# A change to a kernel

A Trainium2 kernel in raw Bass. Each change is traced through the code before it is run; then its result is given, and at the end why.

## The inputs

The reference program's inputs, by name, type and shape:

~~~text
x: float32 [1250, 512]
src: int32 [20000]
dst: int32 [20000]
edge_attr_4: float32 [20000, 4]
L0_gnn_W: float32 [512, 512]
L0_gnn_W_edge: float32 [4, 512]
L0_gnn_att_src: float32 [4, 128]
L0_gnn_att_dst: float32 [4, 128]
L0_gnn_att_edge: float32 [4, 128]
L0_gnn_bias: float32 [512]
L0_gnn_gamma: float32 [512]
L0_gnn_beta: float32 [512]
L0_mix_Wq: float32 [512, 512]
L0_mix_bq: float32 [512]
L0_mix_Wk: float32 [512, 512]
L0_mix_bk: float32 [512]
L0_mix_Wv: float32 [512, 512]
L0_mix_bv: float32 [512]
L0_mix_Wo: float32 [512, 512]
L0_mix_bo: float32 [512]
L0_ffn_rc_w1: float32 [512, 512, 3]
L0_ffn_rc_b1: float32 [512]
L0_ffn_rc_w2: float32 [10, 512, 3]
L0_ffn_rc_b2: float32 [10]
L0_ffn_sh_w1: float32 [256, 512, 9]
L0_ffn_sh_b1: float32 [256]
L0_ffn_sh_w2: float32 [512, 256, 1]
L0_ffn_sh_b2: float32 [512]
L0_ffn_e_w1: float32 [10, 512, 256]
L0_ffn_e_b1: float32 [10, 256]
L0_ffn_e_w2: float32 [10, 256, 512]
L0_ffn_e_b2: float32 [10, 512]
L0_ffn_ln_g: float32 [512]
L0_ffn_ln_b: float32 [512]
~~~

## The kernel

This version passes the check below. Parts that the changes do not touch are left out, as marked.

~~~python
from contextlib import ExitStack
import concourse.bass as bass
from concourse import mybir
F32 = mybir.dt.float32
F32R = mybir.dt.float32r
I32 = mybir.dt.int32
ALU = mybir.AluOpType
ACT = mybir.ActivationFunctionType
AX = mybir.AxisListType
P = 128
N = 1250
D = 512
KT = D // P
NT = -(-N // P)
NP = NT * P
LAST = N - (NT - 1) * P
SPANS = [(0, 512), (512, 512), (1024, N - 1024)]
FULL_SPANS = [(0, 512), (512, 512), (1024, NP - 1024)]
# ... lines 19 to 26 left out
XE, HID = 10, 256
HT = HID // P
RC_TAPS, SH_TAPS = 3, 9
PAD = SH_TAPS // 2
# ... lines 31 to 33 left out
SS = 4
# ... lines 35 to 39 left out
        self.eng, self.sem, self.done = eng, sem, 0
# ... lines 41 to 44 left out
def rows(t):
    return P if t < NT - 1 else LAST
def layer(nc, a, out):
# ... lines 48 to 55 left out
    with ctx:
        def keep(name, shape, dt=F32):
            return ctx.enter_context(nc.sbuf_tensor(name, shape, dt))
        ident = keep("ident", [P, P])
        ones = keep("ones", [P, P])
        x1 = keep("x1", [P, NT, D])
# ... lines 62 to 65 left out
        def gkeep(name, shape, dt=F32):
            return gat.enter_context(nc.sbuf_tensor(name, shape, dt))
# ... lines 68 to 72 left out
        before = gkeep("before", [P, P])
        mix = ExitStack()
        ctx.enter_context(mix)
        def mkeep(name, shape, dt=F32):
            return mix.enter_context(nc.sbuf_tensor(name, shape, dt))
# ... lines 78 to 80 left out
        with ExitStack() as s:
            def sb(name, shape, dt=F32):
                return s.enter_context(nc.sbuf_tensor(name, shape, dt))
            semaphores = []
            def sem(name):
                semaphores.append(nc.alloc_semaphore(name))
                return semaphores[-1]
# ... lines 88 to 102 left out
            row = sb("row", [P, 2, D + GH])
# ... lines 104 to 143 left out
            with nc.Block() as block:
                @block.sync
                def _(sp):
                    sp.dma_start(x1[:, 0:NT - 1, :], a["x"][0:(NT - 1) * P, :].rearrange("(t p) d -> p t d", p=P)).then_inc(s_x, 16)
                    sp.wait_ge(s_zero, 1)
                    sp.dma_start(x1[0:LAST, NT - 1, :], a["x"][(NT - 1) * P:N, :]).then_inc(s_x, 16)
                    sp.dma_start(w_gat[:], a["gat_w"].rearrange("(k p) o -> p k o", p=P)).then_inc(s_w, 16)
                    sp.dma_start(att[:, 0, :], a["att_src"].rearrange("h c -> (h c)").partition_broadcast(P)).then_inc(s_w, 16)
                    sp.dma_start(att[:, 1, :], a["att_dst"].rearrange("h c -> (h c)").partition_broadcast(P)).then_inc(s_w, 16)
# ... lines 153 to 157 left out
                    sp.dma_start(b_v[:], a["bv"].partition_broadcast(P)).then_inc(s_wq, 16)
# ... lines 159 to 162 left out
                    sp.dma_start(att_edge[:], a["att_edge"].rearrange("h c -> (h c)").partition_broadcast(P)).then_inc(s_in, 16)
# ... lines 164 to 176 left out
                def _(pool):
                    step = Steps(pool, s_p)
                    pool.memset(x1[:, NT - 1, :], 0.0).then_inc(s_zero, 1)
# ... lines 180 to 192 left out
                def _(dve):
# ... lines 194 to 213 left out
                    for t in range(NT):
                        if t >= 2:
                            dve.wait_ge(s_tr, t - 1)
                        dve.tensor_scalar(xn[:, t % 2, :], x1[:, t, :], mv[:, t, 0:1], rstd[:, t:t + 1],
                                          ALU.subtract, ALU.mult).then_inc(s_xn, 1)
# ... lines 219 to 256 left out
                    for m in range(KT):
                        for j, (at, n) in enumerate(FULL_SPANS):
# ... lines 259 to 262 left out
                            dve.tensor_tensor(q_t[:, m, at:at + n], q_t[:, m, at:at + n], ksum[:, i % 2, 0:n],
                                              ALU.mult).then_inc(s_ks_out, 1)
# ... lines 265 to 346 left out
        class Attention:
            def __init__(self, s, phase):
                def sb(name, shape, dt=F32):
                    return s.enter_context(nc.sbuf_tensor(f"{name}_{phase}", shape, dt))
                def psum(name):
                    return s.enter_context(nc.psum_tensor(f"{name}_{phase}", [P, 512], F32))
                def sem(name):
                    return s.enter_context(nc.semaphore(f"{name}_{phase}"))
# ... lines 355 to 391 left out
            def tile_logits(self, pe, made, i):
                t, j = TILES[i]
                at, n = SPANS[j]
# ... lines 395 to 400 left out
            def max_row(self, pe, made, j):
                at, n = FULL_SPANS[j]
# ... lines 403 to 409 left out
            def score(self, pe, h, b, u):
                j, m = UNITS[u]
                at, n = FULL_SPANS[j]
# ... lines 413 to 465 left out
            def finish(self, dve, h, b, j, pair):
                at, n = FULL_SPANS[j]
# ... lines 468 to 471 left out
                dve.tensor_tensor(att_out[b * MD:(b + 1) * MD, bass.ds(pair, 1), at:at + n], self.raw[0:MD, r, 0:n],
                                  self.inv[:, r, 0:n], ALU.mult).then_inc(self.s_att, 1)
# ... lines 474 to 494 left out
            def row(self, act, made, b, j):
                at, n = FULL_SPANS[j]
                act.wait_ge(self.s_row, made * 3 + (j + 1))
                act.copy(q_now[b][MD:MD + 1, at:at + n], self.logits_nm[0:1, 0:n]).then_inc(self.s_rowc, 1)
# ... lines 499 to 502 left out
            def copy_sums(self, act, h, b, j):
                n = FULL_SPANS[j][1]
# ... lines 505 to 507 left out
            def act_unit(self, act, p, b, u):
                h = p * 2 + b
                j, m = UNITS[u]
                n = FULL_SPANS[j][1]
# ... lines 512 to 514 left out
                act.activation(self.prob[0:rows(m), u % 3, 0:n], self.logits_mn[u % 2][0:rows(m), 0:n],
# ... lines 516 to 551 left out
        with ExitStack() as s:
            def sb(name, shape, dt=F32):
                return s.enter_context(nc.sbuf_tensor(name, shape, dt))
            def sem(name):
                return s.enter_context(nc.semaphore(name))
# ... lines 557 to 571 left out
            s_lg = sem("logits_ready")
# ... lines 573 to 576 left out
            with nc.Block() as block:
                @block.sync
                def _(sp):
                    def load(k, c):
                        sp.dma_start(targets[k][:], a["dst_row"][bass.ds(c * P, P)].partition_broadcast(P)).then_inc(s_row[k], 16)
# ... lines 582 to 587 left out
                def _(pool):
                    def copy_index(k, c):
                        pool.tensor_copy(src_now[k][:], idx_i[:, bass.ds(c, 1), 0]).then_inc(s_idx, 1)
                    def gather(k):
                        pool.indirect_dma_start(source_now[k][:], None, source_table,
                                                bass.IndirectOffsetOnAxis(ap=src_now[k][:], axis=0)).then_inc(s_got[k], 16)
                    def store(k):
                        pool.indirect_dma_start(max_table, bass.IndirectOffsetOnAxis(ap=key_now[k][:], axis=0),
# ... lines 596 to 623 left out
                def _(dve):
                    def first_edges(p, i):
# ... lines 626 to 628 left out
                        dve.tensor_scalar(other[k][:], targets[k][:], dst_f[:, bass.ds(c, 1)], NEG, ALU.not_equal, ALU.mult)
                        dve.scalar_tensor_tensor(out=scratch_f[k][:], in0=targets[k][:], scalar=dst_f[:, bass.ds(c, 1)], in1=before[:],
                                                 op0=ALU.is_equal, op1=ALU.mult, accum_out=earlier[k][:]).then_inc(s_first, 1)
                    def logits(p, i):
                        dve.wait_ge(s_got[i % GS], (p * (PAIR // GS) + i // GS) * 16 + 16)
                        dve.tensor_tensor(logit_now[i % SS][:], source_now[i % GS][:], logit[:, bass.ds(p * PAIR + i, 1), :],
                                          ALU.add).then_inc(s_lg, 1)
                    def maxima(p, i):
# ... lines 637 to 641 left out
                        dve.scalar_tensor_tensor(out=key_now[k][:], in0=earlier[k][:], scalar=SKIP,
                                                 in1=key[:, bass.ds(c, 1)], op0=ALU.mult, op1=ALU.add)
                        dve.scalar_tensor_tensor(out=row_idx[:, bass.ds(c, 1)], in0=earlier[k][:], scalar=SKIP,
                                                 in1=dst_f[:, bass.ds(c, 1)], op0=ALU.mult, op1=ALU.add)
# ... lines 646 to 659 left out
                def _(act):
                    def keep_logits(p, i):
                        act.wait_ge(s_lg, p * PAIR + (i + 1))
                        act.copy(logit[:, bass.ds(p * PAIR + i, 1), :], logit_now[i % SS][:]).then_inc(s_lc, 1)
# ... lines 664 to 669 left out
                def _(pe):
                    def spread_logits(p, i):
                        c, k = p * PAIR + i, i % SS
                        pe.wait_ge(s_lg, c + 1)
                        pe.wait_ge(s_mx, p * PAIR + max(i - 1, 0))
                        for h in range(GH):
                            ins = pe.matmul(spread[i % 2][:, h, :], logit_now[k][:, h:h + 1].broadcast_to([P, P]), ident[:],
# ... lines 677 to 683 left out
        with ExitStack() as s:
            def sb(name, shape, dt=F32):
                return s.enter_context(nc.sbuf_tensor(name, shape, dt))
            def sem(name):
                return s.enter_context(nc.semaphore(name))
# ... lines 689 to 699 left out
            with nc.Block() as block:
# ... lines 701 to 720 left out
                def _(dve):
# ... lines 722 to 729 left out
                    dve.scalar_tensor_tensor(out=target[:, :, GH:2 * GH], in0=node_max[:], scalar=SLOPE, in1=node_max[:],
                                             op0=ALU.mult, op1=ALU.max).then_inc(s_tg, 1)
        with ExitStack() as s:
            def sb(name, shape, dt=F32):
                return s.enter_context(nc.sbuf_tensor(name, shape, dt))
            def sem(name):
                return s.enter_context(nc.semaphore(name))
# ... lines 737 to 758 left out
            s_add = [sem(f"sums_{k}_added") for k in range(SS)]
            with nc.Block() as block:
                @block.sync
                def _(sp):
                    def load(k, c):
                        sp.dma_start(targets[k][:], a["dst_row"][bass.ds(c * P, P)].partition_broadcast(P)).then_inc(s_row[k], 16)
# ... lines 765 to 768 left out
                def _(pool):
                    def copy_indices(k, c):
                        pool.tensor_copy(idx_now[k][:], idx_i[:, bass.ds(c, 1), :]).then_inc(s_idx, 1)
                    def gather(k):
                        pool.indirect_dma_start(target_now[k][:], None, target_table,
                                                bass.IndirectOffsetOnAxis(ap=idx_now[k][:, 1:2], axis=0)).then_inc(s_got[k], 16)
                        pool.indirect_dma_start(feat[k][:], None, feature_table,
                                                bass.IndirectOffsetOnAxis(ap=idx_now[k][:, 0:1], axis=0)).then_inc(s_got[k], 16)
                    def add(k):
                        pool.indirect_dma_start(sums_table[k], bass.IndirectOffsetOnAxis(ap=row_now[k][:], axis=0),
                                                summed_sb[k][:], None, bounds_check=NP - 1, oob_is_err=False,
                                                compute_op=ALU.add).then_inc(s_add[k], 16)
# ... lines 781 to 804 left out
                    for k in range(SS):
                        pool.wait_ge(s_add[k], 16 * CH // SS)
                @block.vector
                def _(dve):
                    def exponents(p, i):
                        c, k, g = p * PAIR + i, i % SS, i % GS
                        dve.wait_ge(s_row[k], (p * (PAIR // SS) + i // SS) * 16 + 16)
                        dve.tensor_scalar(same[k][:], targets[k][:], dst_f[:, bass.ds(c, 1)], None, ALU.is_equal).then_inc(s_same, 1)
                        dve.wait_ge(s_got[g], (p * (PAIR // GS) + i // GS) * 32 + (GOT + 32))
                        dve.tensor_tensor(expo[k][:], logit[:, bass.ds(c, 1), :], target_now[g][:, 0:GH], ALU.add).then_inc(s_ch, 1)
                        dve.wait_ge(s_ch, c * 3 + 1)
                        dve.scalar_tensor_tensor(out=expo[k][:], in0=expo[k][:], scalar=SLOPE, in1=expo[k][:],
                                                 op0=ALU.mult, op1=ALU.max).then_inc(s_ch, 1)
                        dve.wait_ge(s_ch, c * 3 + 2)
                        dve.tensor_tensor(expo[k][:], expo[k][:], target_now[g][:, GH:2 * GH], ALU.subtract).then_inc(s_ch, 1)
                    def messages(p, i):
# ... lines 821 to 823 left out
                        dve.tensor_tensor(f, f, weight[i % SS][:].unsqueeze(2).broadcast_to([P, GH, GC]), ALU.mult).then_inc(s_msg, 1)
                    def weight_sums(p, i):
                        c, k = p * PAIR + i, i % SS
                        dve.wait_ge(s_add[k], (p * (PAIR // SS) + i // SS) * 16)
                        dve.tensor_copy(row_now[k][:], row_idx[:, bass.ds(c, 1)])
# ... lines 829 to 840 left out
                def _(act):
                    def copy_sums(p, i):
                        c, k, turn = p * PAIR + i, i % SS, p * (PAIR // SS) + i // SS
                        act.wait_ge(s_add[k], turn * 16)
# ... lines 845 to 870 left out
        with ExitStack() as s:
            def sb(name, shape, dt=F32):
                return s.enter_context(nc.sbuf_tensor(name, shape, dt))
            def sem(name):
                return s.enter_context(nc.semaphore(name))
# ... lines 876 to 882 left out
            with nc.Block() as block:
                @block.sync
                def _(sp):
                    sp.dma_start(w_o[:], a["wo_t"].rearrange("(k p) o -> p k o", p=P)).then_inc(s_w, 16)
                    sp.dma_start(b_o[:], a["bo"].partition_broadcast(P)).then_inc(s_w, 16)
# ... lines 888 to 898 left out
                def _(dve):
                    dve.wait_ge(s_w, 32)
                    for t in range(NT):
                        dve.tensor_tensor(x1[:, t, :], x1[:, t, :], b_o[:], ALU.add).then_inc(s_b, 1)
                    for t in range(NT):
                        dve.wait_ge(s_b, t + 1)
                        dve.wait_ge(s_m, t + 1)
                        dve.tensor_tensor(x1[:, t, :], x1[:, t, :], ps[t % 2][:], ALU.add).then_inc(s_x, 1)
        mix.close()
        gat.close()
        with ExitStack() as s:
            def sb(name, shape, dt=F32):
                return s.enter_context(nc.sbuf_tensor(name, shape, dt))
            def sem(name):
                return s.enter_context(nc.semaphore(name))
# ... lines 914 to 935 left out
            with nc.Block() as block:
                @block.sync
                def _(sp):
                    for t in range(NT):
# ... lines 940 to 944 left out
                        if t == 0:
                            for dst, name in ((bias, "gat_bias"), (gamma, "gamma"), (beta, "beta")):
                                sp.dma_start(dst[:], a[name].partition_broadcast(P)).then_inc(s_c, 16)
                @block.vector
                def _(dve):
                    step = Steps(dve, s_d)
                    dve.memset(eps_bn[:], BN_EPS).then_inc(s_eps, 1)
                    for t in range(NT):
# ... lines 953 to 961 left out
                        step(dve.tensor_tensor(f, f, weight[:, b, :].unsqueeze(2).broadcast_to([P, GH, GC]), ALU.mult))
# ... lines 963 to 968 left out
                    for t in range(NT):
                        dve.scalar_tensor_tensor(out=node[:, t, :], in0=mean_ps[:], scalar=-1.0 / N, in1=node[:, t, :],
                                                 op0=ALU.mult, op1=ALU.add).then_inc(s_node, 1)
                    dve.wait_ge(s_dev, 1)
                    step(dve.reciprocal(scale[:], scale[:]))
                    step(dve.tensor_tensor(scale[:], scale[:], gamma[:], ALU.mult))
                    for t in range(NT):
                        dve.wait_ge(s_sq, t + 1)
                        step(dve.tensor_tensor(node[:, t, :], node[:, t, :], scale[:], ALU.mult))
                        step(dve.tensor_tensor(node[:, t, :], node[:, t, :], beta[:], ALU.add))
                        dve.tensor_tensor(x1[:, t, :], x1[:, t, :], node[:, t, :], ALU.add)
                @block.tensor
                def _(pe):
                    for t in range(NT):
                        pe.wait_ge(s_free, t + 1)
                        ins = pe.matmul(mean_ps[:], ones[0:rows(t), :], node[0:rows(t), t, :], start=(t == 0), stop=(t == NT - 1))
                    ins.then_inc(s_mean, 1)
                    for t in range(NT):
                        pe.wait_ge(s_sq, t + 1)
                        pe.matmul(var_ps[:], ones[0:rows(t), :], square[0:rows(t), t % 2, :], start=(t == 0),
# ... lines 989 to 999 left out
        with ExitStack() as s:
            def sb(name, shape, dt=F32):
                return s.enter_context(nc.sbuf_tensor(name, shape, dt))
            def sem(name):
                return s.enter_context(nc.semaphore(name))
            HALO = NP + 2 * PAD
# ... lines 1006 to 1012 stand in the diff
            w_f32 = [sb(f"w_f32_{b}", [P, 2 * EW]) for b in range(2)]
            w_split = [[sb(f"w_{part}_{b}", [P, 2 * EW], F32R) for part in ("hi", "lo")] for b in range(2)]
            rc_b1 = sb("rc_b1", [P, KT])
            rc_b2 = sb("rc_b2", [P, XE])
            sh_b1 = sb("sh_b1", [P, HT])
# ... lines 1018 to 1033 stand in the diff
            negative = rc_act[:, 1 + HT, 0:1024].rearrange("p (b n) -> p b n", b=2)
            stats = sb("f_stats", [P, 6])
            mv = sb("f_mv", [P, NT, 2])
            std = sb("f_std", [P, NT])
            rstd = sb("f_rstd", [P, NT])
            up = [s.enter_context(nc.psum_tensor(f"up{b}", [P, 512], F32)) for b in range(6)]
            down = [s.enter_context(nc.psum_tensor(f"down{b}", [P, 512], F32)) for b in range(2)]
            s_cw = [sem(f"conv_weights_{b}_loaded") for b in range(2)]
            s_chi = sem("conv_weights_high_ready")
            s_clo = sem("conv_weights_low_ready")
            s_bias = sem("biases_loaded")
            s_exp = [sem(f"expert_{b}_loaded") for b in range(2)]
# ... lines 1046 to 1051 stand in the diff
            s_yn = sem("yn_ready")
            s_tr = sem("yn_transposed")
            s_yh = sem("yn_t_high_ready")
            s_yt = sem("yn_t_low_ready")
            s_part = sem("conv_portion_used")
            s_unit = sem("hidden_unit_ready")
            s_act = sem("hidden_unit_activated")
# ... lines 1059 to 1063 left out
            s_lg = sem("router_logits_ready")
# ... lines 1065 to 1070 left out
            s_dn = sem("token_tile_ready")
            s_add = sem("token_tile_added")
# ... lines 1073 to 1075 left out
            PORTIONS = [("rc_w1", m, 0) for m in range(KT)] + [("sh_w1", m, 3 * r) for m in range(HT) for r in range(3)]
            NPOR = len(PORTIONS)
            CONV = (KT + HT) * 3
            EU = HT * 3
# ... lines 1080 to 1084 left out
            def conv_view(w):
                return w[:, 0:CW].rearrange("p (j k o) -> p j k o", j=RC_TAPS, k=KT)
            def layer_view(w, j):
                return w[:, j * EW:(j + 1) * EW].rearrange("p (k o) -> p k o", k=KT if j == 0 else HT)
            with nc.Block() as block:
                @block.sync
                def _(sp):
                    def portion(n):
                        name, m, tap = PORTIONS[n]
                        sp.dma_start(conv_view(w_f32[n % 2]), a[name][m, tap:tap + RC_TAPS].rearrange("j (k p) o -> p j k o", p=P)).then_inc(s_cw[n % 2], 16)
                    for n in range(2):
                        portion(n)
# ... lines 1097 to 1108 stand in the diff
                        portion(n)
                    def expert(b, e):
                        sp.dma_start(layer_view(w_f32[b], 0), a["e_w1"][bass.ds(e, 1), :, :].rearrange("e (k p) o -> p (e k) o", p=P)).then_inc(s_exp[b], 16)
                        sp.dma_start(layer_view(w_f32[b], 1), a["e_w2"][bass.ds(e, 1), :, :].rearrange("e (k p) o -> p (e k) o", p=P)).then_inc(s_exp[b], 16)
                        sp.dma_start(e_b1[b][:], a["e_b1_cols"][bass.ds(e, 1), :, :].rearrange("e p k -> p (e k)")).then_inc(s_exp[b], 16)
                    for b in range(2):
                        sp.wait_ge(s_clo, NPOR - 1 + b)
                        expert(b, b)
                    with sp.Fori(1, XE // 2) as u:
                        for b in range(2):
                            sp.wait_ge(s_elo[0], u * 2 + (b - 1))
                            sp.wait_ge(s_elo[1], u * 2 + (b - 1))
                            sp.wait_ge(s_h, u * (2 * EU) + (b - 1) * EU)
                            expert(b, u * 2 + b)
                    for t in range(NT):
                        sp.wait_ge(s_out, t + 1)
                        sp.dma_start(out[t * P:t * P + rows(t), :], yn[0:rows(t), t, :]).then_inc(s_st, 16)
# ... lines 1126 to 1131 stand in the diff
                    def split_product(bank, terms, start=True, stop=True):
                        passes = [(w[i], x[j]) for w, x in terms for i, j in ((0, 0), (0, 1), (1, 0))]
                        for n, (w, x) in enumerate(passes):
                            ins = pe.matmul(bank, w, x, start=start and n == 0, stop=stop and n == len(passes) - 1)
                        return ins
                    for t in range(NT):
                        pe.wait_ge(s_yn, t + 1)
                        if t >= 2:
                            pe.wait_ge(s_yt, t - 1)
                        for k in range(KT):
                            ins = pe.transpose(down[t % 2][:, k * P:(k + 1) * P], yn[:, t, k * P:(k + 1) * P], ident[:])
# ... lines 1143 to 1146 left out
                    for n, (name, m, tap) in enumerate(PORTIONS):
# ... lines 1148 to 1153 left out
                        for j, (at, width) in enumerate(SPANS):
# ... lines 1155 to 1157 left out
                            for i in range(RC_TAPS):
                                col = at + PAD - (RC_TAPS if router else SH_TAPS) // 2 + tap + i
                                for k in range(KT):
                                    terms.append(((hi[:, i, k, :], lo[:, i, k, :]),
                                                  (yn_t[0][:, k, col:col + width], yn_t[1][:, k, col:col + width])))
                            ins = split_product(up[3 * (output % 2) + j][:, 0:width], terms, begin, end)
                            if end:
                                ins.then_inc(s_unit, 1)
                            elif j == 2:
# ... lines 1167 to 1182 stand in the diff
                        hi, lo = (layer_view(w, 0) for w in w_split[b])
                        for i in range(EU):
                            m, (at, n) = i // 3, SPANS[i % 3]
                            if isinstance(e, int) and e == 0:
                                pe.wait_ge(s_act, CONV - EU + i + 1)
                            else:
                                pe.wait_ge(s_low, e * EU + (i + 1 - EU))
                            split_product(up[i][:, 0:n], [((hi[:, k, m * P:(m + 1) * P], lo[:, k, m * P:(m + 1) * P]),
                                                           (yn_t[0][:, k, PAD + at:PAD + at + n], yn_t[1][:, k, PAD + at:PAD + at + n]))
                                                          for k in range(KT)]).then_inc(s_unit, 1)
                    def second_layer(b, e):
                        pe.wait_ge(s_ehi[1], e + 1)
                        pe.wait_ge(s_elo[1], e + 1)
                        pe.wait_ge(s_hh, e * EU + EU)
                        pe.wait_ge(s_h, e * EU + EU)
                        hi, lo = (layer_view(w, 1) for w in w_split[b])
                        h_hi, h_lo = h_act[b]
                        for t in range(NT):
                            n = rows(t)
                            pe.wait_ge(s_add, e * NT + (NT + t - 1))
                            split_product(down[t % 2][0:n, :], [((h_hi[:, k, t * P:t * P + n], h_lo[:, k, t * P:t * P + n]),
                                                                 (hi[:, k, :], lo[:, k, :])) for k in range(HT)]).then_inc(s_dn, 1)
                    first_layer(0, 0)
                    pe.wait_ge(s_gate, 1)
                    for q in range(3):
                        if q == 2:
                            pe.wait_ge(s_gtc, 1)
                        for t in range(4 * q, min(4 * q + 4, NT)):
                            ins = pe.transpose(down[q % 2][0:XE + 1, (t % 4) * P:(t % 4 + 1) * P], gates[:, t, :], ident[:])
# ... lines 1212 to 1214 left out
                    for t in range(NT):
                        if t >= 2:
                            pe.wait_ge(s_add, t - 1)
                        n = rows(t)
                        for k in range(HT):
                            pe.matmul(down[t % 2][0:n, :], sh_act[:, k, t * P:t * P + n], sh_w2[:, k, :], start=(k == 0), stop=False)
                        pe.matmul(down[t % 2][0:n, :], gates_t[:, t * P:t * P + n], out_bias[:], start=False, stop=True).then_inc(s_dn, 1)
                    with pe.Fori(0, XE // 2 - 1) as u:
# ... lines 1223 to 1226 left out
                    first_layer(1, XE - 1)
                    second_layer(0, XE - 2)
                    second_layer(1, XE - 1)
                @block.scalar
                def _(act):
# ... lines 1232 to 1242 left out
                    def split_expert(b, e, turn, j):
# ... lines 1244 to 1246 left out
                        elif j == 0:
                            act.wait_ge(s_unit, e * EU + (CONV - EU))
                        else:
                            act.wait_ge(s_dn, e * NT)
                        act.copy(w_split[b][0][:, j * EW:(j + 1) * EW], w_f32[b][:, j * EW:(j + 1) * EW]).then_inc(s_ehi[j], 1)
                    act.wait_ge(s_stat, 1)
                    act.activation(std[:], mv[:, :, 1], ACT.Sqrt, bias=eps_ln[:]).then_inc(s_std, 1)
                    split_conv(0)
                    split_conv(1)
                    act.wait_ge(s_zero, 3)
                    for t in range(NT):
                        n = rows(t)
# ... lines 1259 to 1265 stand in the diff
                        if router or tap == SH_TAPS - 3:
                            for j, (at, width) in enumerate(SPANS):
                                act.wait_ge(s_unit, i + 1)
                                bank = up[3 * ((m if router else KT + m) % 2) + j][:, 0:width]
                                if router:
                                    act.activation(rc_act[:, m, PAD + at:PAD + at + width], bank, ACT.Gelu,
                                                   bias=rc_b1[:, m:m + 1]).then_inc(s_act, 1)
                                else:
                                    act.activation(sh_act[:, m, at:at + width], bank, ACT.Silu,
# ... lines 1275 to 1285 left out
                    def hidden(b, e):
                        for i in range(EU + 2):
                            if i < EU:
                                m, n = i // 3, SPANS[i % 3][1]
                                need(act, s_h, e * EU + (i - 2))
                                act.wait_ge(s_unit, e * EU + (CONV + i + 1))
                                act.activation(hidden_f32[:, i % 3, 0:n], up[i][:, 0:n], ACT.Relu,
                                               bias=e_b1[b][:, m:m + 1]).then_inc(s_act, 1)
                            if 0 <= i - 1 < EU:
                                n = SPANS[(i - 1) % 3][1]
                                act.wait_ge(s_low, e * EU + i)
                                act.activation(negative[:, (i - 1) % 2, 0:n], negative[:, (i - 1) % 2, 0:n], ACT.Exp).then_inc(s_ex, 1)
                            if 0 <= i - 2 < EU:
                                m, (at, n) = (i - 2) // 3, SPANS[(i - 2) % 3]
                                if i == 2 and not (isinstance(e, int) and e < 2):
                                    act.wait_ge(s_dn, e * NT)
                                act.wait_ge(s_elu, e * EU + (i - 1))
                                act.copy(h_act[b][0][:, m, at:at + n], hidden_f32[:, (i - 2) % 3, 0:n]).then_inc(s_hh, 1)
                    hidden(0, 0)
                    split_expert(1, 1, 0, 1)
                    split_expert(0, 2, 1, 0)
                    hidden(1, 1)
                    split_expert(0, 2, 1, 1)
                    split_expert(1, 3, 1, 0)
                    with act.Fori(1, XE // 2 - 1) as u:
                        hidden(0, u * 2)
                        split_expert(1, u * 2 + 1, u, 1)
                        split_expert(0, u * 2 + 2, u + 1, 0)
                        hidden(1, u * 2 + 1)
                        split_expert(0, u * 2 + 2, u + 1, 1)
                        split_expert(1, u * 2 + 3, u + 1, 0)
                    hidden(0, XE - 2)
                    split_expert(1, XE - 1, XE // 2 - 1, 1)
                    hidden(1, XE - 1)
# ... lines 1320 to 1322 left out
                def _(dve):
# ... lines 1324 to 1328 left out
                    def split_expert(b, e, j):
                        cols = slice(j * EW, (j + 1) * EW)
# ... lines 1331 to 1333 left out
                    dve.memset(rc_act[:], 0.0).then_inc(s_zero, 1)
                    for t in range(NT):
                        step(dve.bn_stats(stats[:], x1[:, t, :]))
# ... lines 1337 to 1342 left out
                    for part in range(2):
                        dve.tensor_copy(yn_t[part][:], rc_act[:]).then_inc(s_zero, 1)
# ... lines 1345 to 1347 left out
                    def to_columns(t):
                        n = rows(t)
                        dve.wait_ge(s_yh, t + 1)
                        cols = slice(PAD + t * P, PAD + t * P + n)
                        dve.tensor_tensor(yn_t[1][:, :, cols], down[t % 2][:].rearrange("p (k n) -> p k n", k=KT)[:, :, 0:n],
                                          yn_t[0][:, :, cols], ALU.subtract).then_inc(s_yt, 1)
                    for t in range(NT):
                        dve.tensor_scalar(yn[:, t, :], x1[:, t, :], mv[:, t, 0:1], rstd[:, t:t + 1],
                                          ALU.subtract, ALU.mult).then_inc(s_yn, 1)
                        if t >= 1:
                            to_columns(t - 1)
# ... lines 1359 to 1367 stand in the diff
                        dve.wait_ge(s_lg, t + 1)
                        dve.tensor_tensor(logits[:, t, :], down[t % 2][:, 0:XE], rc_b2[:], ALU.add).then_inc(s_lgc, 1)
                    dve.wait_ge(s_lgc, NT)
                    def spread(v):
                        return v.unsqueeze(2).broadcast_to([P, NT, XE])
                    for r, hot in enumerate((first, second)):
                        step(dve.tensor_reduce(top[:, r, :], logits[:], AX.X, ALU.max))
                        step(dve.tensor_tensor(place, logits[:], spread(top[:, r, :]), ALU.not_equal))
                        step(dve.scalar_tensor_tensor(out=place, in0=place, scalar=float(XE), in1=number,
                                                      op0=ALU.mult, op1=ALU.add))
                        step(dve.tensor_reduce(which[:], place, AX.X, ALU.min))
                        step(dve.tensor_tensor(hot, number, spread(which[:]), ALU.is_equal))
                        if r == 0:
                            step(dve.scalar_tensor_tensor(out=logits[:], in0=hot, scalar=NEG, in1=logits[:],
                                                          op0=ALU.mult, op1=ALU.add))
# ... lines 1383 to 1386 left out
                    step(dve.tensor_tensor(share[:, 1, :], share[:, 1, :], share[:, 0, :], ALU.mult))
                    step(dve.tensor_tensor(first, first, spread(share[:, 0, :]), ALU.mult))
                    step(dve.tensor_tensor(second, second, spread(share[:, 1, :]), ALU.mult))
                    step(dve.memset(gates[:, :, XE:XE + 1], 1.0))
                    dve.tensor_tensor(gates[:, :, 0:XE], first, second, ALU.add).then_inc(s_gate, 1)
                    for n in range(GATES_AT + 2, NPOR):
                        split_conv(n)
# ... lines 1394 to 1400 stand in the diff
                                need(dve, s_elu, e * EU + (i - 1))
# ... lines 1402 to 1407 stand in the diff
                                dve.scalar_tensor_tensor(out=hidden_f32[:, r, 0:n], in0=negative[:, (i - 1) % 2, 0:n], scalar=-1.0,
                                                         in1=hidden_f32[:, r, 0:n], op0=ALU.add, op1=ALU.add).then_inc(s_elu, 1)
                            if 0 <= i - 2 < EU:
                                m, (at, n) = (i - 2) // 3, SPANS[(i - 2) % 3]
# ... lines 1412 to 1425 stand in the diff
                        dve.wait_ge(s_gt, q + 1)
                        dve.tensor_copy(gates_t[:, q * 512:q * 512 + n], down[q % 2][0:XE + 1, 0:n]).then_inc(s_gtc, 1)
                    for t in range(NT):
                        n = rows(t)
                        dve.wait_ge(s_dn, t + 1)
# ... lines 1431 to 1455 stand in the diff
                        ins = dve.bn_aggr(mv[:, t, :], stats[:])
                        if t == NT - 1:
                            ins.then_inc(s_stat, 1)
                        else:
                            step(ins)
                    dve.wait_ge(s_std, 2)
                    step(dve.reciprocal(rstd[:], std[:]))
                    for t in range(NT):
                        step(dve.tensor_scalar(yn[:, t, :], yn[:, t, :], mv[:, t, 0:1], rstd[:, t:t + 1], ALU.subtract, ALU.mult))
                        step(dve.tensor_tensor(yn[:, t, :], yn[:, t, :], ln_g[:], ALU.mult))
                        dve.tensor_tensor(yn[:, t, :], yn[:, t, :], x1[:, t, :], ALU.add).then_inc(s_out, 1)
def lay_out(v):
# ... lines 1468 to 1475 left out
    return {
# ... lines 1477 to 1484 left out
        "rc_w1": c(v["L0_ffn_rc_w1"].reshape(KT, P, D, RC_TAPS).transpose(0, 3, 2, 1)), "rc_b1": v["L0_ffn_rc_b1"],
        "rc_w2": c(v["L0_ffn_rc_w2"].transpose(2, 1, 0)), "rc_b2": v["L0_ffn_rc_b2"],
        "sh_w1": c(v["L0_ffn_sh_w1"].reshape(HT, P, D, SH_TAPS).transpose(0, 3, 2, 1)), "sh_b1": v["L0_ffn_sh_b1"],
        "sh_w2": c(v["L0_ffn_sh_w2"][:, :, 0].T), "sh_b2": v["L0_ffn_sh_b2"],
        "e_w1": v["L0_ffn_e_w1"], "e_b1_cols": c(v["L0_ffn_e_b1"].reshape(XE, HT, P).transpose(0, 2, 1)), "e_w2": v["L0_ffn_e_w2"], "e_b2": v["L0_ffn_e_b2"],
        "ln_g": v["L0_ffn_ln_g"], "ln_b": v["L0_ffn_ln_b"],
# ... lines 1491 to 1498 left out
    ins = {name: nc.dram_tensor(f"in_{name}", v.shape, mybir.dt.from_np(v.dtype), kind="ExternalInput").ap()
           for name, v in laid.items()}
# ... lines 1501 to 1504 left out
~~~

## The check

Each version is built for the chip and then run in the instruction-level simulator with its race detector on. The run must end, and the outputs must be finite and agree with the reference within bounds. A version can fail by a data race, a semaphore race, a deadlock, NaN or inf, wrong values, a read of memory that it has not written, or a refusal by the build. The simulator fills memory that was never written with NaN and refuses most reads of bytes that still belong to an earlier tile. The race detector takes semaphore waits and drains, with what follows from them, as order. Queue order serves between TensorE's matmuls and transposes, except in the row-tile case below; on another engine it does not order a compute instruction's write after an earlier compute instruction's read, whatever the distance. It also counts as data races, when nothing orders them, two engines on one PSUM bank and 32-partition quadrant, reads included; two matmuls from different row tiles of one tiling mode into one bank and quadrant; and two Pool instructions in which different Q7 cores both read or both write the same 16 partitions, the cores being counted from each operand's start partition. A wait on an engine's compute instruction covers its earlier compute instructions. Most reads of SBUF or PSUM bytes last written under another tensor's name are refused, padding included.

## Change 1, to the kernel above

~~~diff
--- before.py
+++ after.py
@@ -1006,7 +1006,7 @@
             yn = sb("yn", [P, NT, D])
             yn_t = [sb(f"yn_t_{part}", [P, KT, HALO], F32R) for part in ("hi", "lo")]
             rc_act = sb("rc_act", [P, KT, HALO])
-            rc_w2 = sb("rc_w2", [P, RC_TAPS, KT, XE])
+            rc_w2 = sb("rc_w2", [P, KT, RC_TAPS * 32])
             sh_w2 = sb("sh_w2", [P, HT, D])
             CW = RC_TAPS * KT * P
             EW = KT * HID
@@ -1018,16 +1018,19 @@
             e_b1 = [sb(f"e_b1_{b}", [P, HT]) for b in range(2)]
             out_bias = sb("out_bias", [XE + 1, D])
             ln_g = sb("ln_g", [P, D])
-            ln_b = sb("ln_b", [P, D])
             h_act = [[sb(f"h_{part}_{b}", [P, HT, N], F32R) for part in ("hi", "lo")] for b in range(2)]
             hidden_f32 = sb("hidden_f32", [P, 3, 512])
             logits = sb("logits", [P, NT, XE])
-            first, second, place, number = (hidden_f32[:, i // 2, i % 2 * 256:i % 2 * 256 + NT * XE]
-                                            .rearrange("p (t e) -> p t e", e=XE) for i in range(4))
             number_i = sb("number_i", [P, NT, XE], I32)
             top = sb("top", [P, 2, NT])
             which = sb("which", [P, NT])
             share = sb("share", [P, 2, NT])
+            first, second, place, number = (rc_act[:, 1 + HT, i * 128:i * 128 + NT * XE].rearrange("p (t e) -> p t e", e=XE)
+                                            for i in range(4))
+            tap_sel = sb("tap_sel", [P, XE])
+            ln_b = hidden_f32[:, 2, :]
+            tap_sum = tap_sel[0:RC_TAPS * 32, :]
+            tap_out = hidden_f32[0:RC_TAPS * 32].rearrange("p a b -> p (a b)")[:, 0:HALO]
             gates = sb("gates", [P, NT, XE + 1])
             gates_t = rc_act[0:XE + 1, 0, 0:N]
             sh_act = rc_act[:, 1:1 + HT, 0:N]
@@ -1046,6 +1049,9 @@
             s_ehi = [sem(f"expert_layer_{j}_high_ready") for j in range(2)]
             s_elo = [sem(f"expert_layer_{j}_low_ready") for j in range(2)]
             s_iota = sem("expert_numbers_ready")
+            s_wz = sem("router_weights_zeroed")
+            s_tap = sem("tap_outputs_ready")
+            s_tapc = sem("tap_outputs_copied")
             s_zero = sem("halos_zeroed")
             s_stat = sem("variance_of_x1_then_z_ready")
             s_std = sem("deviation_of_x1_then_z_ready")
@@ -1097,12 +1103,14 @@
                     with nc.allow_non_contiguous_dma(reason="small vectors, one number for a partition"):
                         sp.dma_start(rc_b1[:], a["rc_b1"].rearrange("(k p) -> p k", p=P)).then_inc(s_bias, 16)
                         sp.dma_start(sh_b1[:], a["sh_b1"].rearrange("(k p) -> p k", p=P)).then_inc(s_bias, 16)
-                        sp.dma_start(rc_w2[:], a["rc_w2"].rearrange("j (k p) o -> p j k o", p=P)).then_inc(s_bias, 16)
+                        sp.wait_ge(s_wz, 1)
+                        for j in range(RC_TAPS):
+                            sp.dma_start(rc_w2[:, :, 32 * j:32 * j + XE], a["rc_w2"][j].rearrange("(k p) o -> p k o", p=P)).then_inc(s_bias, 16)
                     sp.dma_start(rc_b2[:], a["rc_b2"].partition_broadcast(P)).then_inc(s_bias, 16)
                     sp.dma_start(out_bias[0:XE, :], a["e_b2"]).then_inc(s_bias, 16)
                     sp.dma_start(out_bias[XE:XE + 1, :], a["sh_b2"].partition_broadcast(1)).then_inc(s_bias, 16)
                     sp.dma_start(ln_g[:], a["ln_g"].partition_broadcast(P)).then_inc(s_bias, 16)
-                    sp.dma_start(ln_b[:], a["ln_b"].partition_broadcast(P)).then_inc(s_bias, 16)
+                    sp.dma_start(ln_b, a["ln_b"].partition_broadcast(P)).then_inc(s_bias, 16)
                     sp.dma_start(sh_w2[:], a["sh_w2"].rearrange("(k p) o -> p k o", p=P)).then_inc(s_bias, 16)
                     for n in range(2, NPOR):
                         sp.wait_ge(s_clo, n - 1)
@@ -1126,6 +1134,7 @@
                     sp.wait_ge(s_st, 16 * NT)
                 @block.gpsimd
                 def _(pool):
+                    pool.memset(rc_w2[:], 0.0).then_inc(s_wz, 1)
                     pool.iota(number_i[:], pattern=[[0, NT], [1, XE]], base=0, channel_multiplier=0).then_inc(s_iota, 1)
                 @block.tensor
                 def _(pe):
@@ -1167,16 +1176,20 @@
                                 ins.then_inc(s_part, 1)
                         if n == ROUTE_AFTER:
                             pe.wait_ge(s_act, KT * 3)
-                            pe.wait_ge(s_bias, 144)
+                            pe.wait_ge(s_bias, 176)
+                            for j, (at, width) in enumerate(FULL_SPANS):
+                                if j == 2:
+                                    pe.wait_ge(s_tapc, 2 + RC_TAPS)
+                                for k in range(KT):
+                                    ins = pe.matmul(down[j % 2][0:RC_TAPS * 32, 0:width], rc_w2[:, k, :], rc_act[:, k, PAD + at:PAD + at + width],
+                                                    start=(k == 0), stop=(k == KT - 1))
+                                ins.then_inc(s_tap, 1)
+                            pe.wait_ge(s_tapc, 2 + 3 * RC_TAPS)
                             for t in range(NT):
                                 if t >= 2:
                                     pe.wait_ge(s_lgc, t - 1)
-                                for j in range(RC_TAPS):
-                                    col = t * P + PAD - RC_TAPS // 2 + j
-                                    for k in range(KT):
-                                        ins = pe.matmul(down[t % 2][:, 0:XE], rc_act[:, k, col:col + P], rc_w2[:, j, k, :],
-                                                        start=(j == 0 and k == 0), stop=(j == RC_TAPS - 1 and k == KT - 1))
-                                ins.then_inc(s_lg, 1)
+                                pe.matmul(down[t % 2][:, 0:XE], tap_out[:, PAD + t * P:PAD + (t + 1) * P], tap_sum,
+                                          start=True, stop=True).then_inc(s_lg, 1)
                     def first_layer(b, e):
                         pe.wait_ge(s_ehi[0], e + 1)
                         pe.wait_ge(s_elo[0], e + 1)
@@ -1259,7 +1272,7 @@
                         act.wait_ge(s_tr, t + 1)
                         act.copy(yn_t[0][:, :, PAD + t * P:PAD + t * P + n],
                                  down[t % 2][:].rearrange("p (k n) -> p k n", k=KT)[:, :, 0:n]).then_inc(s_yh, 1)
-                    act.wait_ge(s_bias, 144)
+                    act.wait_ge(s_bias, 176)
                     i = 0
                     for n, (name, m, tap) in enumerate(PORTIONS):
                         router = name == "rc_w1"
@@ -1359,9 +1372,20 @@
                     to_columns(NT - 1)
                     for n in range(GATES_AT + 2):
                         split_conv(n)
-                    dve.wait_ge(s_bias, 144)
-                    for t in range(NT):
-                        step(dve.tensor_tensor(x1[:, t, :], x1[:, t, :], ln_b[:], ALU.add))
+                    dve.wait_ge(s_bias, 176)
+                    for t in range(NT):
+                        step(dve.tensor_tensor(x1[:, t, :], x1[:, t, :], ln_b, ALU.add))
+                    dve.memset(tap_out, 0.0).then_inc(s_tapc, 1)
+                    dve.memset(tap_sum, 0.0).then_inc(s_tapc, 1)
+                    dve.wait_ge(s_tapc, 2)
+                    for j, (at, width) in enumerate(FULL_SPANS):
+                        dve.wait_ge(s_tap, j + 1)
+                        for i in range(RC_TAPS):
+                            rows_i = slice(32 * i, 32 * i + XE)
+                            col = PAD + at - (i - RC_TAPS // 2)
+                            dve.tensor_copy(tap_out[rows_i, col:col + width], down[j % 2][rows_i, 0:width]).then_inc(s_tapc, 1)
+                            if j == 0:
+                                dve.tensor_copy(tap_sum[rows_i, :], ident[rows_i, rows_i])
                     dve.wait_ge(s_iota, 1)
                     step(dve.tensor_copy(number, number_i[:]))
                     for t in range(NT):
@@ -1394,7 +1418,7 @@
                     split_expert(0, 0, 0)
                     split_expert(0, 0, 1)
                     split_expert(1, 1, 0)
-                    def hidden(b, e):
+                    def hidden(b, e, before=None):
                         for i in range(EU + 2):
                             if i < EU:
                                 m, n = i // 3, SPANS[i % 3][1]
@@ -1402,6 +1426,8 @@
                                 dve.wait_ge(s_act, e * EU + (CONV + i + 1))
                                 dve.tensor_scalar(negative[:, i % 2, 0:n], up[i][:, 0:n], e_b1[b][:, m:m + 1], 0.0,
                                                   ALU.add, ALU.min).then_inc(s_low, 1)
+                            if before is not None and i >= EU:
+                                add(before, i - EU)
                             if 0 <= i - 1 < EU:
                                 n, r = SPANS[(i - 1) % 3][1], (i - 1) % 3
                                 dve.wait_ge(s_ex, e * EU + i)
@@ -1412,14 +1438,17 @@
                                 dve.wait_ge(s_hh, e * EU + (i - 1))
                                 dve.tensor_tensor(h_act[b][1][:, m, at:at + n], hidden_f32[:, (i - 2) % 3, 0:n],
                                                   h_act[b][0][:, m, at:at + n], ALU.subtract).then_inc(s_h, 1)
-                    def add(e):
-                        for t in range(NT):
-                            n = rows(t)
-                            dve.wait_ge(s_dn, e * NT + (NT + t + 1))
-                            dve.wait_ge(s_add, e * NT + (t + 1))
-                            dve.scalar_tensor_tensor(out=yn[0:n, t, :], in0=down[t % 2][0:n, :],
-                                                     scalar=gates[0:n, t, bass.ds(e, 1)], in1=yn[0:n, t, :],
-                                                     op0=ALU.mult, op1=ALU.add).then_inc(s_add, 1)
+                    def add(e, t):
+                        n = rows(t)
+                        dve.wait_ge(s_dn, e * NT + (NT + t + 1))
+                        dve.wait_ge(s_add, e * NT + (t + 1))
+                        dve.scalar_tensor_tensor(out=yn[0:n, t, :], in0=down[t % 2][0:n, :],
+                                                 scalar=gates[0:n, t, bass.ds(e, 1)], in1=yn[0:n, t, :],
+                                                 op0=ALU.mult, op1=ALU.add).then_inc(s_add, 1)
+                    def hidden_and_add(b, e, before):
+                        hidden(b, e, before)
+                        for t in range(2, NT):
+                            add(before, t)
                     hidden(0, 0)
                     for q in range(3):
                         n = SPANS[q][1]
@@ -1431,25 +1460,21 @@
                         dve.tensor_tensor(yn[0:n, t, :], yn[0:n, t, :], down[t % 2][0:n, :], ALU.add).then_inc(s_add, 1)
                     split_expert(1, 1, 1)
                     split_expert(0, 2, 0)
-                    hidden(1, 1)
-                    add(0)
+                    hidden_and_add(1, 1, 0)
                     split_expert(0, 2, 1)
                     split_expert(1, 3, 0)
                     with dve.Fori(1, XE // 2 - 1) as u:
-                        hidden(0, u * 2)
-                        add(u * 2 - 1)
+                        hidden_and_add(0, u * 2, u * 2 - 1)
                         split_expert(1, u * 2 + 1, 1)
                         split_expert(0, u * 2 + 2, 0)
-                        hidden(1, u * 2 + 1)
-                        add(u * 2)
+                        hidden_and_add(1, u * 2 + 1, u * 2)
                         split_expert(0, u * 2 + 2, 1)
                         split_expert(1, u * 2 + 3, 0)
-                    hidden(0, XE - 2)
-                    add(XE - 3)
+                    hidden_and_add(0, XE - 2, XE - 3)
                     split_expert(1, XE - 1, 1)
-                    hidden(1, XE - 1)
-                    add(XE - 2)
-                    add(XE - 1)
+                    hidden_and_add(1, XE - 1, XE - 2)
+                    for t in range(NT):
+                        add(XE - 1, t)
                     dve.wait_ge(s_add, (XE + 1) * NT)
                     for t in range(NT):
                         step(dve.bn_stats(stats[:], yn[:, t, :]))
~~~

### Trace

1. The hunks in order.
- `rc_w2` becomes [128, 4, 96].
- The `ln_b` tensor goes; `ln_b` aliases `hidden_f32[:, 2, :]`. `first, second, place, number` move to `rc_act[:, 3, ...]`. New are `tap_sel`, `tap_sum` (96 partitions) and `tap_out` (`hidden_f32`, 96 partitions, 1288 columns).
- New semaphores `s_wz`, `s_tap`, `s_tapc`.
- SP waits on `s_wz`, then loads `rc_w2` in three DMAs; `ln_b` loads into the alias.
- Pool zeroes `rc_w2`.
- PE: `s_bias` 176, tap matmuls into `down[j % 2]`, then one matmul per tile with `tap_out` and `tap_sum`.
- ACT: `s_bias` 176.
- DVE: `s_bias` 176, two memsets, tap copies, `ident` copies.
- DVE `hidden` gains `before`; `add` is per tile; `hidden_and_add` replaces the call pairs.

2. `s_bias`. Before: rc_b1, sh_b1, rc_w2, rc_b2, two out_bias, ln_g, ln_b, sh_w2 = 9 DMAs = 144. Now 11 DMAs = 176, and all three waits ask for the full count. The memset of `rc_w2` precedes its DMAs through `sp.wait_ge(s_wz, 1)`, and PE sees both through `s_bias` 176.

3. Space. `ln_b` frees 2048 bytes per partition. `rc_w2` grows from 480 to 1536 bytes and `tap_sel` adds 40, so the total shrinks.

4. Shapes. HALO = 1280 + 8 = 1288, within the 1536 columns of `hidden_f32`. The copy column is `col = 4 + at - (i - 1)`. For j=0, i=2 it is 3. For j=2, i=0 it is 1029, ending at 1285. Both are in range. The matmul output is [96, at most 512], one bank. Copies start at partitions 0, 32 and 64, with source and destination on the same partitions.

5. Values. Row group i, column `PAD + token - (i-1)`, holds tap i of that token. Output token T thus takes tap i from token T + i - 1, as in the old `col = t*P + PAD - 1 + j`. For T=0, tap 0, column 4 is not copied (the i=0 copy starts at 5) and keeps the memset zero, which equals the halo. `ident[rows_i, rows_i]` gives a 10×10 identity in each group, so the sum is right.

6. `ln_b` against `tap_out`. `ln_b` is flat columns 1024 to 1535 and `tap_out` is 0 to 1287, so they overlap in 1024 to 1287 on partitions 0 to 95. Is the memset ordered after the reads? Every read is `step(dve.tensor_tensor(..., ln_b, ALU.add))`. The body of `Steps` is left out; its fields `eng, sem, done` and its use between dependent operations suggest a wait after each. No fault is shown by the printed lines. The DMA write of `ln_b` is covered by `dve.wait_ge(s_bias, 176)`.

7. `s_tapc` by hand. The memsets give 1 and 2, and `dve.wait_ge(s_tapc, 2)` orders them before the copies. The `tap_out` copies then give 3, 4, 5 (j=0), 6, 7, 8 (j=1) and 9, 10, 11 (j=2). PE at j=2 rewrites `down[0]` after `s_tapc` 5, the last j=0 read of that bank. PE's `2 + 3 * RC_TAPS` = 11 is the last copy.

8. The `tap_sum` copies carry no increment. Are they ordered before PE reads `tap_sum`? They are issued at j=0, before the copy that gives 11. The check states that a wait on an engine's compute instruction covers its earlier compute instructions, so `pe.wait_ge(s_tapc, 11)` covers them. It also covers the j=1 and j=2 reads of both banks before the t=0 and t=1 matmuls. From t=2 on, `s_lgc` t-1 frees the bank.

9. First tap matmuls against earlier readers of `down`. The readers are the ACT copy (`s_yh`) and `to_columns` (`s_yt`). The old code wrote the same banks at this point. The convolution matmuls before it read `yn_t[1]`, which those DVE reads produce, and the wait for them is in lines 1143 to 1153, left out. The new writes come no earlier than the old ones.

10. Cycle test at the router. PE needs DVE's tap copies, which follow `split_conv` up to `GATES_AT + 1`. In the old code PE at t=2 needed `s_lgc` 1, which DVE gives later still. DVE's `s_tap` wait needs PE to be at `ROUTE_AFTER`, as `s_lg` did. No new cycle forms.

11. `number` now lives in `rc_act[:, 3, 384:484]`. Plane 3 is k=3 of the tap matmuls' moving operand, and ACT's Gelu writes it. Is `step(dve.tensor_copy(number, number_i[:]))` after PE's reads? It follows `dve.wait_ge(s_tap, 3)`, which is incremented by the last tap matmul. The Trainium skill, TensorE: Matmul & The Clock Gate, states that matmuls end in program order. ACT's writes come before that through `pe.wait_ge(s_act, KT * 3)`. The logits matmuls no longer read `rc_act`. `first` (0 to 99), `second` (128 to 227) and `place` (256 to 355) are written later and do not overlap.

12. `negative` covers `rc_act[:, 3, 0:1024]`, the same bytes. The last read is the unstepped `dve.tensor_tensor(gates[:, :, 0:XE], first, second, ALU.add).then_inc(s_gate, 1)`. The next write is `negative[:, 0, 0:512]` in DVE's `hidden(0, 0)` at i=0, on the same engine, where queue order does not count. What waits lie between?
- `dve.wait_ge(s_act, CONV + 1)` leads to ACT's Relu, then `s_unit` 19, then PE's `first_layer(0, 0)`. That comes before `pe.wait_ge(s_gate, 1)`, so `s_gate` itself is not on this path.
- `first_layer(0, 0)` starts with `pe.wait_ge(s_elo[0], 1)`. DVE's `split_expert(0, 0, 0)` writes the low part and is issued after the gates instruction. Its increment line is left out, but `s_elo` is the low-ready semaphore of that split.
- A wait on that DVE instruction covers the earlier gates read. The chain is `s_elo[0]`, PE, `s_unit`, ACT, `s_act`, DVE, and it orders the write after the read.

13. ACT's Relu writes `hidden_f32[:, 0]`, over `tap_out`. It waits on `s_unit` 19 from PE matmuls issued after the logits matmuls that read `tap_out`. DVE's `ln_b` reads and `tap_out` writes precede those matmuls through `s_tapc` 11. `sh_act` is planes 1 and 2 and is untouched.

14. Interleaved `add`. In `hidden(1, 1, 0)`, EU = 6. At i=6, `add(0, 0)` waits on `s_dn` 11, and at i=7 `add(0, 1)` waits on 12. PE's `second_layer(0, 0)` needs `s_h` 6, given in `hidden(0, 0)`, and `s_elo[1]` 1, given earlier. For t=0 and t=1 it needs `s_add` 9 and 10, from the shared adds.
- The PE loop body is left out. Its tail runs `first_layer(e+1)` and then `second_layer(e)`. `first_layer(1, 1)` needs `s_low` up to 6, from the earlier `hidden`.
- So `s_dn` 11 and 12 do not depend on the work that DVE defers at i=6 and i=7 (`s_elu` 12, `s_h` 11 and 12).
- ACT's `s_dn` wait for e=2 is 20, and it lies in the next `hidden`.

15. Last trip. `hidden_and_add(1, 9, 8)` waits on `s_dn` 91 and 92. `second_layer(0, 8)` follows `first_layer(1, 9)` and needs `s_h` 54 and `s_add` 89 and 90, all from earlier DVE work. The adds stay in order t=0 to 9 per expert, so the `s_add` counts are unchanged and end at 110. They read `down` and `yn`, which the neighbouring `hidden` instructions do not touch.

16. Weighing. Counts agree, indices are in range, and no cycle appears. The riskiest new access is the `negative` write over `first` and `second`, closed by `pe.wait_ge(s_elo[0], e + 1)` through `s_unit` and `s_act`. Next is the `tap_out` memset over `ln_b`, which rests on the wait in `step`. A data race in one of these aliases is the remaining possibility. The forecast is a pass.

Verdict before the run: it passes the check (chance of passing: 72 in 100).

### Result

The version passed the check.

## Why change 1 passed

A near version failed with a data race:

~~~text
PsumBankConflict: PSUM bank conflict (core 0): PE WRITE(down0) and the earlier PE WRITE(down0) both use PSUM bank 6, partitions 0-31, and nothing orders them: the earlier instruction is PE instruction #2770 and engine PE is only synchronized with PE instructions through #2769. PSUM collision: two Tensor Engine matmuls from different row tiles (stationary operands at SBUF partitions 0 and 32, tiling mode 32x128) write the same PSUM bank quadrant (partitions 0-127 and 0-127) without ordering. The PE array runs different row tiles of one tiling mode concurrently; on trn2 this is NRT error 1004 (PSUM_COLLISION) at 4 or more fp32 columns per matmul and silently wrong sums at 1-2 columns.
[cut]
~~~

From that version to this one:

~~~diff
--- before.py
+++ after.py
@@ -1028,5 +1028,7 @@
             first, second, place, number = (rc_act[:, 1 + HT, i * 128:i * 128 + NT * XE].rearrange("p (t e) -> p t e", e=XE)
                                             for i in range(4))
+            tap_sel = sb("tap_sel", [P, XE])
             ln_b = hidden_f32[:, 2, :]
+            tap_sum = tap_sel[0:RC_TAPS * 32, :]
             tap_out = hidden_f32[0:RC_TAPS * 32].rearrange("p a b -> p (a b)")[:, 0:HALO]
             gates = sb("gates", [P, NT, XE + 1])
@@ -1178,19 +1180,15 @@
                             for j, (at, width) in enumerate(FULL_SPANS):
                                 if j == 2:
-                                    pe.wait_ge(s_tapc, 2)
+                                    pe.wait_ge(s_tapc, 2 + RC_TAPS)
                                 for k in range(KT):
                                     ins = pe.matmul(down[j % 2][0:RC_TAPS * 32, 0:width], rc_w2[:, k, :], rc_act[:, k, PAD + at:PAD + at + width],
                                                     start=(k == 0), stop=(k == KT - 1))
                                 ins.then_inc(s_tap, 1)
-                            pe.wait_ge(s_tapc, 4)
+                            pe.wait_ge(s_tapc, 2 + 3 * RC_TAPS)
                             for t in range(NT):
                                 if t >= 2:
                                     pe.wait_ge(s_lgc, t - 1)
-                                for j in range(RC_TAPS):
-                                    col = t * P + PAD - RC_TAPS // 2 + j
-                                    rows_j = slice(32 * j, 32 * j + XE)
-                                    ins = pe.matmul(down[t % 2][:, 0:XE], tap_out[rows_j, col:col + P], ident[rows_j, rows_j],
-                                                    start=(j == 0), stop=(j == RC_TAPS - 1))
-                                ins.then_inc(s_lg, 1)
+                                pe.matmul(down[t % 2][:, 0:XE], tap_out[:, PAD + t * P:PAD + (t + 1) * P], tap_sum,
+                                          start=True, stop=True).then_inc(s_lg, 1)
                     def first_layer(b, e):
                         pe.wait_ge(s_ehi[0], e + 1)
@@ -1379,8 +1377,14 @@
                         step(dve.tensor_tensor(x1[:, t, :], x1[:, t, :], ln_b, ALU.add))
                     dve.memset(tap_out, 0.0).then_inc(s_tapc, 1)
+                    dve.memset(tap_sum, 0.0).then_inc(s_tapc, 1)
+                    dve.wait_ge(s_tapc, 2)
                     for j, (at, width) in enumerate(FULL_SPANS):
-                        dve.wait_ge(s_tapc, j + 1)
                         dve.wait_ge(s_tap, j + 1)
-                        dve.tensor_copy(tap_out[:, PAD + at:PAD + at + width], down[j % 2][0:RC_TAPS * 32, 0:width]).then_inc(s_tapc, 1)
+                        for i in range(RC_TAPS):
+                            rows_i = slice(32 * i, 32 * i + XE)
+                            col = PAD + at - (i - RC_TAPS // 2)
+                            dve.tensor_copy(tap_out[rows_i, col:col + width], down[j % 2][rows_i, 0:width]).then_inc(s_tapc, 1)
+                            if j == 0:
+                                dve.tensor_copy(tap_sum[rows_i, :], ident[rows_i, rows_i])
                     dve.wait_ge(s_iota, 1)
                     step(dve.tensor_copy(number, number_i[:]))
~~~

The riskiest place is the sum of the three router taps. The near version did it with three matmuls per tile into `down[t % 2][:, 0:XE]`, with stationary operands `tap_out[rows_j, col:col + P]` starting at partitions 0, 32 and 64 and no wait between them. The message names two PE writes to `down0` with stationary operands at partitions 0 and 32, tiling mode 32x128; these are likely j=0 and j=1 of one tile.

The deciding rule comes from the message and from the Trainium skill, PSUM — Partial Sum Buffer, which agree: different row tiles of one tiling mode cannot write one bank and quadrant at once, and queue order does not separate them.

This version issues one `pe.matmul(down[t % 2][:, 0:XE], tap_out[:, PAD + t * P:PAD + (t + 1) * P], tap_sum, start=True, stop=True)` over 96 partitions from partition 0, so no second row tile writes the bank. The tap shift moves into the DVE copies through `col = PAD + at - (i - RC_TAPS // 2)`. The two memsets zero the 22 unused rows of each group of 32. `pe.wait_ge(s_tapc, 2 + 3 * RC_TAPS)`, value 11, orders all copies before the matmul. On the chip: not run.

The trace in hindsight. The forecast was right. Steps 5, 7 and 8 traced lines that differ from the near version, but no step tested PE row tiles, the risk that the near version shows. Step 12 says `first_layer(0, 0)` "starts with `pe.wait_ge(s_elo[0], 1)`"; its first line waits on `s_ehi[0]` and `s_elo[0]` comes second, so the chain stands. Step 14 missed ACT's `split_expert(0, 2, 1, 1)`, whose last branch also waits on `s_dn` 20, after `hidden(1, 1)`. Steps 6, 9, 10, 12 and 14 rested on left-out lines. The pass settles, for the simulator, the `ln_b` and `negative` aliases and the absence of a cycle.

To carry over. When a change adds or regroups matmuls into one PSUM bank, list the start partition and row count of each stationary operand: short slices that start at 0, 32 and 64 are different row tiles, and within one tiling mode PE queue order does not keep their writes to one bank and quadrant apart.
